# A change to a kernel

A Trainium2 kernel in Tile. Each change is traced through the code before it is run; then its result is given, and at the end why.

## The inputs

The reference program's inputs, by name, type and shape:

~~~text
x: float32 [32, 128, 128]
ctx_1024: float32 [32, 77, 128]
mask_1x1xSxS2_ik0: int32 [1, 1, 128, 77]
L0_xattn_W_q: float32 [128, 128]
L0_xattn_b_q: float32 [128]
L0_xattn_W_k: float32 [128, 128]
L0_xattn_b_k: float32 [128]
L0_xattn_W_v: float32 [128, 128]
L0_xattn_b_v: float32 [128]
L0_xattn_W_o: float32 [128, 128]
L0_xattn_b_o: float32 [128]
L0_ffn_Wp: float32 [128, 128]
L0_ffn_sim_matrix: float32 [8, 128]
L0_ffn_temperature: float32 []
L0_ffn_W1: float32 [8, 128, 512]
L0_ffn_b1: float32 [8, 512]
L0_ffn_W2: float32 [8, 512, 128]
L0_ffn_b2: float32 [8, 128]
~~~

## The kernel

This version passes the check below.

~~~python
import math
from contextlib import ExitStack
import concourse.bass as bass
import concourse.tile as tile
from concourse import mybir
from concourse.masks import make_identity
from concourse._compat import with_exitstack
F32 = mybir.dt.float32
I32 = mybir.dt.int32
U32 = mybir.dt.uint32
BF16 = mybir.dt.bfloat16
AF = mybir.ActivationFunctionType
ALU = mybir.AluOpType
AX = mybir.AxisListType
PSUM = bass.MemoryType.PSUM
P = 128
NB = 32
S = 128
SK = 77
D = 128
H = 16
DK = D // H
G = 4
J = H // G
E = 8
F = 512
FC = F // P
BB = 4
NBLK = NB // BB
TB = BB * S
W = 256
WH = W // P
LIST = NB * S
NT = (2 * NB * S + E * (W - 1)) // W
EARLY = 5
NT1 = -(-(2 * EARLY * TB - E * (W - 1)) // W)
NT2 = NT - NT1
ROW = D + 1
NPART = 3 * H
SCALE = 1.0 / math.sqrt(DK)
WCOLS = F + FC * D + FC + D
AHEAD = 3
ZR = 8
FAR = 1 << 20
EPS_LN = 1e-5
EPS_L2SQ = 1e-24
NEG = -3e38
@with_exitstack
def kernel_body(
    ctx: ExitStack,
    tc: tile.TileContext,
    x: bass.AP,
    ctxT_d: bass.AP,
    mask: bass.AP,
    wqT_d: bass.AP,
    bq_d: bass.AP,
    wkT_d: bass.AP,
    bk_d: bass.AP,
    wvT_d: bass.AP,
    bv_d: bass.AP,
    woT_d: bass.AP,
    bo_d: bass.AP,
    wpT_d: bass.AP,
    sim_d: bass.AP,
    temp_d: bass.AP,
    w1_d: bass.AP,
    b1T_d: bass.AP,
    w2_d: bass.AP,
    b2T_d: bass.AP,
    out: bass.AP,
):
    nc = tc.nc
    cpool = ctx.enter_context(tc.tile_pool(name="const", bufs=1))
    keep = ctx.enter_context(tc.tile_pool(name="keep", bufs=1))
    ctx.enter_context(tc.manual_schedule())
    def const_load(shape, src, name, eng):
        t = cpool.tile(shape, F32, name=name)
        eng.dma_start(out=t, in_=src)
        return t
    wkT = const_load([D, D], wkT_d, "wkT", nc.scalar)
    wqT = const_load([D, D], wqT_d, "wqT", nc.scalar)
    bk = const_load([D, 1], bk_d, "bk", nc.scalar)
    mask_sb = cpool.tile([S, SK], I32, name="mask_sb")
    nc.scalar.dma_start(out=mask_sb, in_=mask)
    bq = const_load([D, 1], bq_d, "bq", nc.scalar)
    x2, ctxT = [], []
    def load_block():
        i = len(x2)
        x2.append(keep.tile([S, BB, D], F32, name=f"x2_{i}"))
        nc.sync.dma_start(
            out=x2[i], in_=x[i * BB : (i + 1) * BB].rearrange("b s d -> s b d")
        )
        ctxT.append(cpool.tile([D, BB * SK], F32, name=f"ctxT{i}"))
        nc.sync.dma_start(out=ctxT[i], in_=ctxT_d[:, i * BB * SK : (i + 1) * BB * SK])
    load_block()
    load_block()
    wvT = const_load([D, D], wvT_d, "wvT", nc.sync)
    ident = cpool.tile([P, P], F32, name="ident")
    make_identity(nc, ident)
    neghalf = cpool.tile([P, 2 * BB], F32, name="neghalf")
    nc.gpsimd.memset(neghalf, -0.5)
    wo = cpool.tile([P, 2, D], F32, name="wo")
    nc.gpsimd.memset(wo, 0.0)
    ones_bf = cpool.tile([P, P], BF16, name="ones_bf")
    nc.gpsimd.memset(ones_bf, 1.0)
    before = cpool.tile([P, P], BF16, name="before")
    nc.gpsimd.affine_select(
        before, ones_bf, pattern=[[1, P]], compare_op=ALU.is_gt, fill=0.0,
        base=0, channel_multiplier=-1,
    )
    sel = cpool.tile([P, H, SK], BF16, name="sel")
    nc.gpsimd.memset(sel, 0.0)
    nc.gpsimd.affine_select(
        sel, sel, pattern=[[0, H], [-1, SK]], compare_op=ALU.not_equal, fill=1.0,
        base=-NPART, channel_multiplier=1,
    )
    seen = cpool.tile([S, SK], F32, name="seen")
    nc.vector.memset(seen, NEG)
    zeros = cpool.tile([S, SK], F32, name="zeros")
    nc.vector.memset(zeros, 0.0)
    ones_k = cpool.tile([SK, SK], F32, name="ones_k")
    nc.vector.memset(ones_k, 1.0)
    warm = cpool.tile([P, 1], F32, name="warm")
    nc.scalar.activation(warm, neghalf[:, 0:1], AF.Exp)
    ident_bf = cpool.tile([P, P], BF16, name="ident_bf")
    nc.vector.tensor_copy(ident_bf, ident)
    headmask = cpool.tile([P, J], F32, name="headmask")
    nc.vector.tensor_reduce(
        headmask,
        ident.rearrange("p (g j d) -> p j g d", g=G, j=J),
        AX.XY,
        ALU.add,
    )
    lower = cpool.tile([P, 1], F32, name="lower")
    nc.vector.tensor_reduce(
        lower,
        ident.rearrange("p (m h d) -> p h m d", m=H // 2, h=2)[:, 0],
        AX.XY,
        ALU.add,
    )
    upper = cpool.tile([P, 1], F32, name="upper")
    nc.vector.tensor_scalar(upper, lower, -1.0, 1.0, op0=ALU.mult, op1=ALU.add)
    hsel = cpool.tile([NPART, H], F32, name="hsel")
    nc.vector.tensor_reduce(
        hsel, ident[:NPART, :NPART].rearrange("p (a h) -> p h a", h=H), AX.X, ALU.add
    )
    bqs = cpool.tile([D, 1], F32, name="bqs")
    def iota(shape, pattern, name, base=0, channel=0):
        t = cpool.tile(shape, F32, name=name)
        nc.gpsimd.iota(
            t, pattern=pattern, base=base, channel_multiplier=channel,
            allow_small_or_imprecise_dtypes=True,
        )
        return t
    vblks = []
    def clear_values():
        v = cpool.tile([SK, BB, H, 4 * DK], F32, name=f"vblk{len(vblks)}")
        nc.gpsimd.memset(v, 0.0)
        fields = v.rearrange("k b (a c h) e -> k b a c h e", a=2, h=2)
        for a in range(2):
            for h in range(2):
                at0 = 2 * DK * h + DK * (1 - a)
                nc.gpsimd.memset(fields[:, :, a, :, h, at0 : at0 + DK], 1.0)
        vblks.append(v)
    top = keep.tile([P, NB, 2], F32, name="top")
    run = keep.tile([P, E], F32, name="run")
    lists = nc.dram_tensor("lists", (E * LIST, ROW), F32, kind="Internal").ap()
    wall = nc.dram_tensor("wall", (E, P, WCOLS), F32, kind="Internal").ap()
    both = nc.dram_tensor("both", (2 * NB * S, D), F32, kind="Internal").ap()
    def unordered(ins, group):
        tc.declare_no_dep(ins.ins, group=group, reason="rows differ")
        tc.add_to_no_dep_group(group, ins.ins)
    def beyond(ins):
        tc.declare_no_dep(ins.ins, group="first tiles", reason="slots behind theirs")
        tc.add_to_no_dep_group("later slots", ins.ins)
    def inverse_root(pool, out, v, tag):
        n = v.shape[-1]
        nc.gpsimd.tensor_tensor(out, v, neghalf[:, :n], ALU.pow)
        t = pool.tile([P, n], F32, tag=tag, name=tag)
        nc.gpsimd.tensor_tensor(t, out, out, ALU.mult)
        nc.gpsimd.tensor_tensor(t, t, v, ALU.mult)
        nc.gpsimd.tensor_scalar(t, t, -0.5, 1.5, op0=ALU.mult, op1=ALU.add)
        nc.gpsimd.tensor_tensor(out, out, t, ALU.mult)
    att = ExitStack()
    a1 = ctx.enter_context(tc.tile_pool(name="att1", bufs=1))
    p2 = ctx.enter_context(tc.tile_pool(name="att2", bufs=2))
    p3 = ctx.enter_context(tc.tile_pool(name="att3", bufs=3))
    psum = att.enter_context(tc.tile_pool(name="psum", bufs=1, space=PSUM))
    psA01 = psum.tile([P, 2, 512], F32, name="psA01")
    psA2 = psum.tile([P, 512], F32, name="psA2")
    psA3 = psum.tile([P, 512], F32, name="psA3")
    psB01 = psum.tile([P, 2, 512], F32, name="psB01")
    psB2 = psum.tile([P, 512], F32, name="psB2")
    psB3 = psum.tile([P, 512], F32, name="psB3")
    psA = [psA01[:, 0, :], psA01[:, 1, :], psA2, psA3]
    psB = [psB01[:, 0, :], psB01[:, 1, :], psB2, psB3]
    zrow = cpool.tile([P, ZR * ROW], F32, name="zrow")
    def clear(n):
        nc.sync.dma_start(
            out=lists[n * P * ZR : (n + 1) * P * ZR, :].rearrange("(p n) c -> p (n c)", n=ZR),
            in_=zrow,
        )
    made = {}
    def load_output():
        made["woT"] = const_load([D, D], woT_d, "woT", nc.sync)
        with nc.allow_non_contiguous_dma(reason="one column"):
            made["bv"] = const_load([D, 1], bv_d.rearrange("a d -> d a"), "bv", nc.sync)
        made["bo"] = const_load([1, D], bo_d, "bo", nc.sync)
        for n in range(H):
            a, m = divmod(n, H // 2)
            nc.sync.dma_start(
                out=wo[2 * DK * m + DK * a : 2 * DK * m + DK * (a + 1), a, :],
                in_=woT_d[n * DK : (n + 1) * DK, :],
            )
    def load_gate():
        made["wpT"] = const_load([D, D], wpT_d, "wpT", nc.sync)
        made["sim"] = const_load([E, D], sim_d, "sim", nc.sync)
        made["temp"] = const_load([P, 1], temp_d.to_broadcast([P, 1]), "temp", nc.sync)
        made["b2T"] = const_load([D, E], b2T_d, "b2T", nc.sync)
    def output_bias(bank):
        nc.tensor.matmul(bank[0:1, :D], made["bv"], made["woT"], start=True, stop=True)
        bsum = a1.tile([1, D], F32, name="bsum")
        nc.vector.tensor_tensor(bsum, bank[0:1, :D], made["bo"], ALU.add)
        bparts = a1.tile([1, 3, D], BF16, name="bparts")
        rest = a1.tile([1, D], F32, name="rest")
        nc.vector.tensor_copy(bparts[:, 0, :], bsum)
        nc.vector.tensor_tensor(rest, bsum, bparts[:, 0, :], ALU.subtract)
        nc.vector.tensor_copy(bparts[:, 1, :], rest)
        nc.vector.tensor_tensor(bparts[:, 2, :], rest, bparts[:, 1, :], ALU.subtract)
        bo3 = made["bo3"] = a1.tile([3, D], BF16, name="bo3")
        nc.sync.dma_start(out=bo3, in_=bparts.rearrange("a n d -> a (n d)"))
    def expert_bias(bank):
        nc.tensor.transpose(bank[:E, :D], made["b2T"], ident)
        made["b2"] = a1.tile([E, D], F32, name="b2")
        nc.vector.tensor_copy(made["b2"], bank[:E, :D])
    def lay_out(e):
        if e < E:
            nc.sync.dma_start(out=wall[e, :, :F], in_=w1_d[e])
            nc.sync.dma_start(
                out=wall[e, :, F : F + FC * D].rearrange("p (c d) -> p c d", c=FC),
                in_=w2_d[e].rearrange("(c p) d -> p c d", p=P),
            )
            return
        with nc.allow_non_contiguous_dma(reason="a few bytes a partition, once"):
            nc.sync.dma_start(
                out=wall[:, :, F + FC * D : F + FC * D + FC].rearrange("e p c -> p e c"),
                in_=b1T_d.rearrange("p (e c) -> p e c", e=E),
            )
        nc.sync.dma_start(
            out=wall[:, :, F + FC * D + FC :],
            in_=made["b2"].unsqueeze(1).to_broadcast([E, P, D]),
        )
    def similarities():
        sq = a1.tile([E, D], F32, name="simsq")
        nc.vector.tensor_tensor(sq, made["sim"], made["sim"], ALU.mult)
        sn = a1.tile([P, 1], F32, name="simnorm")
        nc.gpsimd.memset(sn, 1.0)
        nc.vector.tensor_reduce(sn[:E], sq, AX.X, ALU.add)
        nc.vector.tensor_scalar(sn[:E], sn[:E], EPS_L2SQ, None, op0=ALU.max)
        rn = a1.tile([P, 1], F32, name="simroot")
        inverse_root(a1, rn, sn, "simroot_t")
        made["simn"] = a1.tile([E, D], F32, name="simn")
        nc.vector.tensor_scalar(made["simn"], made["sim"], rn[:E], None, op0=ALU.mult)
        rtemp = made["rtemp"] = a1.tile([P, 1], F32, name="rtemp")
        nc.vector.reciprocal(rtemp, made["temp"])
    def turn_gate(bank):
        nc.tensor.transpose(bank[:, :E], made["simn"], ident[:E, :E])
        nc.tensor.transpose(bank[:, E : E + D], made["wpT"], ident)
        made["simT"] = a1.tile([D, E], F32, name="simT")
        nc.vector.tensor_copy(made["simT"], bank[:, :E])
        made["wp"] = a1.tile([D, D], F32, name="wp")
        nc.vector.tensor_copy(made["wp"], bank[:, E : E + D])
    def join_gate(bank):
        wps = made["wps"] = a1.tile([D, D + E], F32, name="wps")
        nc.vector.tensor_copy(wps[:, :D], made["wpT"])
        nc.tensor.matmul(bank[:, :E], made["wp"], made["simT"], start=True, stop=True)
        nc.vector.tensor_copy(wps[:, D:], bank[:, :E])
    mvs, inv, shift = {}, {}, {}
    def mv_of(k):
        if k not in mvs:
            mvs[k] = p2.tile([S, 2, BB, 2], F32, tag="mv", name="mv")
        return mvs[k]
    def stats(mv, src):
        st = p3.tile([S, nc.vector.BN_STATS_DIM], F32, tag="st", name="st")
        nc.vector.bn_stats(st, src)
        nc.vector.bn_aggr(mv, st)
    def stats1(i, b):
        stats(mv_of(i - 3)[:, 1, b, :], x2[i][:, b, :])
    def roots(k):
        lo, hi = (0 if k >= 0 else BB), (2 * BB if k + 3 < NBLK else BB)
        mv = mvs[k].rearrange("s a b c -> s (a b) c")
        ve = p2.tile([P, 2 * BB], F32, tag="ve", name="ve")
        rs = p2.tile([P, 2 * BB], F32, tag="rs", name="rs")
        sh = p2.tile([P, 2 * BB], F32, tag="sh", name="sh")
        cols = slice(lo, hi)
        nc.gpsimd.tensor_scalar(ve[:, cols], mv[:, cols, 1], EPS_LN, None, op0=ALU.add)
        inverse_root(p2, rs[:, cols], ve[:, cols], "rs_t")
        nc.gpsimd.tensor_tensor(sh[:, cols], mv[:, cols, 0], rs[:, cols], ALU.mult)
        nc.gpsimd.tensor_scalar(sh[:, cols], sh[:, cols], -1.0, None, op0=ALU.mult)
        inv[k], shift[k] = rs, sh
    def normed(dst, i, b, k, second):
        c = b + (0 if second else BB)
        nc.scalar.activation(
            dst, x2[i][:, b, :], AF.Identity,
            bias=shift[k][:, c : c + 1], scale=inv[k][:, c : c + 1],
        )
    xns, xnTs, qs, ks, kblks = {}, {}, {}, {}, {}
    def norm1(i):
        xns[i] = p2.tile([S, BB, D], F32, tag="xn", name="xn")
        for b in range(BB):
            normed(xns[i][:, b, :], i, b, i - 3, False)
    def turn1(i, bank):
        for b in range(BB):
            nc.tensor.transpose(bank[:, b * S : (b + 1) * S], xns[i][:, b, :], ident)
        xnTs[i] = p2.tile([D, TB], F32, tag="xnT", name="xnT")
        nc.scalar.copy(xnTs[i], bank)
    def project_q(i, bank):
        nc.tensor.matmul(bank, wqT, xnTs[i], start=True, stop=True)
        qs[i] = p2.tile([D, TB], F32, tag="q", name="q")
        nc.scalar.activation(qs[i], bank, AF.Identity, bias=bqs, scale=SCALE)
    def project_k(i, bank):
        nc.tensor.matmul(bank[:, : BB * SK], wkT, ctxT[i], start=True, stop=True)
        ks[i] = p2.tile([D, BB, SK], F32, tag="k", name="k")
        nc.scalar.activation(
            ks[i].rearrange("d b k -> d (b k)"), bank[:, : BB * SK], AF.Identity, bias=bk
        )
    def spread_k(i):
        kblks[i] = p2.tile([D, BB, J, SK], F32, tag="kblk", name="kblk")
        for j in range(J):
            nc.scalar.activation(
                kblks[i][:, :, j, :], ks[i], AF.Copy, scale=headmask[:, j : j + 1]
            )
    def project_v(i, bank):
        for b in range(BB):
            nc.tensor.matmul(
                bank[:SK, b * D : (b + 1) * D], ctxT[i][:, b * SK : (b + 1) * SK], wvT,
                start=True, stop=True,
            )
        src = bank[:SK].rearrange("k (b a c h d) -> k b a c h d", b=BB, a=2, h=2, d=DK)
        dst = vblks[i % 2].rearrange("k b (a c h) e -> k b a c h e", a=2, h=2)
        for a in range(2):
            for h in range(2):
                at0 = 2 * DK * h + DK * a
                nc.scalar.copy(
                    dst[:, :, a, :, h, at0 : at0 + DK], src[:, :, a, :, h, :]
                )
    mxs, parts, pTs, cTs, sums = {}, {}, {}, {}, {}
    def maxima(t):
        i, b = divmod(t, BB)
        for g in range(G):
            nc.tensor.matmul(
                psA[g][:, : J * SK], ident_bf, maskq.rearrange("s j k -> s (j k)"),
                start=True, stop=False,
            )
        for g in range(G):
            rows = slice(32 * g, 32 * g + 32)
            nc.tensor.matmul(
                psA[g][:, : J * SK],
                qs[i][rows, b * S : (b + 1) * S],
                kblks[i][rows, b].rearrange("d j k -> d (j k)"),
                start=False, stop=True,
            )
        mxs[t] = p3.tile([S, H], F32, tag="mx", name="mx")
        nc.vector.tensor_reduce(
            mxs[t][:, : 2 * J].rearrange("s (g j) -> s g j", g=2),
            psA01[:, :, : J * SK].rearrange("s g (j k) -> s g j k", j=J),
            AX.X, ALU.max,
        )
        for g in (2, 3):
            nc.vector.tensor_reduce(
                mxs[t][:, g * J : (g + 1) * J],
                psA[g][:, : J * SK].rearrange("s (j k) -> s j k", j=J),
                AX.X, ALU.max,
            )
    def split(t):
        p = p3.tile([S, 3, H], BF16, tag="parts", name="parts")
        r = p3.tile([S, H], F32, tag="rest", name="rest_m")
        nc.gpsimd.tensor_copy(p[:, 0, :], mxs[t])
        nc.gpsimd.tensor_tensor(r, mxs[t], p[:, 0, :], ALU.subtract)
        nc.gpsimd.tensor_copy(p[:, 1, :], r)
        nc.gpsimd.tensor_tensor(p[:, 2, :], r, p[:, 1, :], ALU.subtract)
        parts[t] = p
    def turn_parts(t):
        nc.tensor.matmul(
            psA[3][:NPART, :S], parts[t].rearrange("s n h -> s (n h)"), ident_bf,
            start=True, stop=True,
        )
        nc.scalar.copy(adds[t % 3][:NPART], psA[3][:NPART, :S])
    def exponentials(t):
        i, b = divmod(t, BB)
        for j in range(J):
            for g in range(G):
                rows = slice(32 * g, 32 * g + 32)
                nc.tensor.matmul(
                    psB[g][:SK, j * S : (j + 1) * S],
                    kblks[i][rows, b, j, :],
                    qs[i][rows, b * S : (b + 1) * S],
                    start=(j == 0), stop=False,
                )
        for g in range(G):
            for j in range(J):
                nc.tensor.matmul(
                    psB[g][:SK, j * S : (j + 1) * S], sel[: NPART + SK, g * J + j, :],
                    adds[t % 3], start=False, stop=(j == J - 1),
                )
        pTs[t] = p2.tile([SK, H, S], F32, tag="pT", name="pT")
        nc.scalar.activation(
            pTs[t][:, : 2 * J, :].rearrange("k (g j) s -> k g (j s)", g=2),
            psB01[:SK], AF.Exp,
        )
        for g in (2, 3):
            nc.scalar.activation(
                pTs[t][:, g * J : (g + 1) * J, :].rearrange("k j s -> k (j s)"),
                psB[g][:SK], AF.Exp,
            )
    def context(t):
        i, b = divmod(t, BB)
        pc = psB[0][:, : 2 * S].rearrange("p (a s) -> p a s", a=2)
        for a in range(2):
            for h in range(2):
                for c in range(4):
                    n = a * (H // 2) + 2 * c + h
                    sums[t] = nc.tensor.matmul(
                        pc[32 * c : 32 * c + 32, a, :], vblks[i % 2][:, b, n, :],
                        pTs[t][:, n, :], start=(h == 0), stop=(h == 1),
                    )
        dn = p2.tile([P, S], F32, tag="dn", name="dn")
        nc.scalar.activation(dn, pc[:, 0, :], AF.Copy, scale=upper)
        nc.vector.scalar_tensor_tensor(
            dn, pc[:, 1, :], lower, dn, op0=ALU.mult, op1=ALU.add
        )
        nc.vector.reciprocal(dn, dn)
        rd = p2.tile([P, S], F32, tag="rd", name="rd")
        nc.vector.stream_shuffle(rd, dn, [p ^ DK for p in range(32)])
        cTs[t] = p2.tile([P, 2, S], F32, tag="cT", name="cT")
        nc.vector.tensor_tensor(
            cTs[t], pc, rd.unsqueeze(1).to_broadcast([P, 2, S]), ALU.mult
        )
    def output(t):
        i, b = divmod(t, BB)
        po = psA[1][:, :D]
        nc.tensor.matmul(po, ones_bf[:3, :], made["bo3"], start=True, stop=False)
        for a in range(2):
            nc.tensor.matmul(
                po, cTs[t][:, a, :], wo[:, a, :], start=False, stop=(a == 1)
            )
        nc.vector.tensor_tensor(x2[i][:, b, :], po, x2[i][:, b, :], ALU.add)
        stats(mv_of(i)[:, 0, b, :], x2[i][:, b, :])
    rows, xn2Ts, nsqs, gates, hots, picks, places, slots = ({} for _ in range(8))
    def norm2(k):
        rows[k] = p2.tile([P, 2, BB, ROW], F32, tag="rows", name="rows")
        nc.gpsimd.iota(
            rows[k][:, :, :, D : D + 1].bitcast(I32),
            pattern=[[1, 2], [2 * S, BB], [0, 1]],
            base=2 * S * BB * k, channel_multiplier=2,
        )
        for b in range(BB):
            normed(rows[k][:, 0, b, :D], k, b, k, True)
        nc.scalar.copy(rows[k][:, 1, :, :D], rows[k][:, 0, :, :D])
    def turn2(k, bank):
        for b in range(BB):
            nc.tensor.transpose(bank[:, b * S : (b + 1) * S], rows[k][:, 0, b, :D], ident)
        xn2Ts[k] = p2.tile([D, TB], F32, tag="xn2T", name="xn2T")
        nc.scalar.copy(xn2Ts[k], bank)
    def project_gate(k, h, bank):
        if h == 0:
            nsqs[k] = p2.tile([P, BB], F32, tag="nsq", name="nsq")
            gates[k] = p2.tile([P, BB, E], F32, tag="gate", name="gate")
        pp = bank[:, : 2 * (D + E)].rearrange("s (b e) -> s b e", b=2)
        for b in range(2):
            c = 2 * h + b
            nc.tensor.matmul(
                pp[:, b, :], xn2Ts[k][:, c * S : (c + 1) * S], made["wps"], start=True, stop=True
            )
        for b in range(2):
            junk = p2.tile([S, D], F32, tag="junk", name="junk")
            nc.scalar.activation(
                junk, pp[:, b, :D], AF.Square,
                accum_out=nsqs[k][:, 2 * h + b : 2 * h + b + 1],
            )
        nc.vector.tensor_copy(gates[k][:, 2 * h : 2 * h + 2, :], pp[:, :, D:])
    def gate_scale(k):
        nsq, gate = nsqs[k], gates[k]
        nc.gpsimd.tensor_scalar(nsq, nsq, EPS_L2SQ, None, op0=ALU.max)
        rn = p2.tile([P, BB], F32, tag="rn", name="rn")
        inverse_root(p2, rn, nsq, "rn_t")
        nc.gpsimd.tensor_scalar(rn, rn, made["rtemp"], None, op0=ALU.mult)
        nc.gpsimd.tensor_tensor(
            gate, gate, rn.unsqueeze(2).to_broadcast([P, BB, E]), ALU.mult
        )
    def choose(k):
        gate = gates[k]
        best = p2.tile([P, BB, E], F32, tag="best", name="best")
        at = p2.tile([P, BB, E], U32, tag="at", name="at")
        for b in range(BB):
            nc.vector.max(best[:, b, :], gate[:, b, :])
            nc.vector.max_index(at[:, b, :], best[:, b, :], gate[:, b, :])
        nc.vector.tensor_copy(top[:, k * BB : (k + 1) * BB, :], best[:, :, 0:2])
        atf = p2.tile([P, BB, 2], F32, tag="atf", name="atf")
        nc.vector.tensor_copy(atf, at[:, :, 0:2])
        hot = p2.tile([P, BB, 2, E], F32, tag="hot", name="hot")
        nc.vector.tensor_tensor(
            hot.rearrange("p b k e -> p (b k) e"),
            made["iota_e"].unsqueeze(1).to_broadcast([P, 2 * BB, E]),
            atf.rearrange("p b k -> p (b k)").unsqueeze(2).to_broadcast([P, 2 * BB, E]),
            ALU.is_equal,
        )
        pick = p2.tile([P, BB, E], BF16, tag="pick", name="pick")
        nc.vector.tensor_tensor(pick, hot[:, :, 0, :], hot[:, :, 1, :], ALU.max)
        hots[k], picks[k] = hot, pick
    def count(k, bank):
        pick = picks[k]
        before_ps, all_ps = bank[:, : BB * E], bank[:, 256 : 256 + E]
        nc.tensor.matmul(
            before_ps, before, pick.rearrange("p b e -> p (b e)"), start=True, stop=False
        )
        for b in range(BB - 1):
            nc.tensor.matmul(
                before_ps[:, (b + 1) * E :].rearrange("p (n e) -> p n e", e=E),
                ones_bf,
                pick[:, b : b + 1, :].to_broadcast([P, BB - 1 - b, E]),
                start=False, stop=(b == BB - 2),
            )
        for b in range(BB):
            nc.tensor.matmul(
                all_ps, ones_bf, pick[:, b, :], start=(b == 0), stop=(b == BB - 1)
            )
        places[k] = p2.tile([P, BB, E], F32, tag="place", name="place")
        nc.vector.tensor_tensor(
            places[k],
            before_ps.rearrange("p (b e) -> p b e", e=E),
            run.unsqueeze(1).to_broadcast([P, BB, E]),
            ALU.add,
        )
        nc.vector.tensor_tensor(run, all_ps, run, ALU.add)
    def slot_of(k):
        hot = hots[k]
        for n in range(2):
            nc.gpsimd.tensor_tensor(hot[:, :, n, :], hot[:, :, n, :], places[k], ALU.mult)
        slotf = p2.tile([P, BB, 2], F32, tag="slotf", name="slotf")
        nc.vector.tensor_reduce(
            slotf.rearrange("p b k -> p (b k)"),
            hot.rearrange("p b k e -> p (b k) e"), AX.X, ALU.add,
        )
        slots[k] = p2.tile([P, BB, 2], U32, tag="slot", name="slot")
        nc.vector.tensor_scalar(slots[k], slotf, float(FAR), None, op0=ALU.add)
    def send(k, lo, hi, after=None):
        for n in range(lo, hi):
            b, c = divmod(n, 2)
            ins = nc.gpsimd.indirect_dma_start(
                out=lists,
                out_offset=bass.IndirectOffsetOnAxis(ap=slots[k][:, b, c : c + 1], axis=0),
                in_=rows[k][:, c, b, :],
                in_offset=None,
                bounds_check=E * LIST - 1,
                oob_is_err=False,
            )
            unordered(ins, "lists")
            if k >= EARLY:
                beyond(ins)
            if after is not None and n == lo:
                tc.add_manual_dep(
                    ins.ins, after.ins.name,
                    mybir.DependencyInfo(
                        mybir.DependencyClass.Sync, mybir.DependencyReason.SCHED_ONLY
                    ),
                    reason="not beside the value product",
                )
    project_k(0, psB[2])
    nc.vector.tensor_scalar(bqs, bq, SCALE, None, op0=ALU.mult)
    for b in range(BB):
        stats1(0, b)
    roots(-3)
    spread_k(0)
    nc.vector.copy_predicated(seen, mask_sb, zeros)
    maskq = cpool.tile([S, J, SK], BF16, name="maskq")
    nc.vector.tensor_copy(maskq, seen.unsqueeze(1).to_broadcast([S, J, SK]))
    nc.tensor.transpose(psA[0][:SK, :S], seen, ident)
    seenT = a1.tile([SK, S], F32, name="seenT")
    nc.vector.tensor_copy(seenT, psA[0][:SK, :S])
    vis = a1.tile([SK, S], F32, name="vis")
    nc.vector.tensor_scalar(vis, seenT, -1.0, None, op0=ALU.is_ge)
    nc.tensor.matmul(psA[1][:SK, :S], ones_k, vis, start=True, stop=True)
    xns[0] = p2.tile([S, BB, D], F32, tag="xn", name="xn")
    for b in range(BB):
        nc.vector.tensor_scalar(
            xns[0][:, b, :], x2[0][:, b, :],
            inv[-3][:, BB + b : BB + b + 1], shift[-3][:, BB + b : BB + b + 1],
            op0=ALU.mult, op1=ALU.add,
        )
    turn1(0, psB[0])
    project_q(0, psB[1])
    nc.vector.tensor_scalar(
        sel[:NPART], hsel.unsqueeze(2).to_broadcast([NPART, H, SK]), -1.0, None,
        op0=ALU.mult,
    )
    nc.vector.reciprocal(vis, psA[1][:SK, :S])
    maskT = a1.tile([SK, S], BF16, name="maskT")
    nc.vector.scalar_tensor_tensor(
        maskT, vis, 0.0, seenT, op0=ALU.mult, op1=ALU.add
    )
    adds = []
    for n in range(3):
        m = a1.tile([NPART + SK, S], BF16, name=f"adds{n}")
        nc.sync.dma_start(out=m[NPART:], in_=maskT)
        adds.append(m)
    for b in range(BB):
        stats1(1, b)
    clear_values()
    project_v(0, psB[3])
    load_block()
    load_output()
    tb = ctx.enter_context(tc.tile_pool(name="tab", bufs=1))
    taken = tb.tile([P, E], F32, name="taken")
    upto = tb.tile([P, E, E], F32, name="upto")
    where, voids = [], []
    def set_up():
        made["iota_e"] = iota([P, E], [[1, E]], "iota_e")
        made["iota_t"] = iota([P, NT2], [[1, NT2]], "iota_t")
        made["iota_w"] = iota([P, WH], [[P, WH]], "iota_w", channel=1)
        made["begin"] = iota([P, E], [[LIST, E]], "begin", base=-FAR)
        nc.vector.tensor_copy(run, made["begin"])
        nc.vector.tensor_tensor(
            upto,
            made["iota_e"].unsqueeze(1).to_broadcast([P, E, E]),
            made["iota_e"].unsqueeze(2).to_broadcast([P, E, E]),
            ALU.is_le,
        )
    def table(name, nt, rest):
        def new(shape, what, dtype=F32):
            return tb.tile(shape, dtype, name=what + name)
        def by_tile(t):
            return t.unsqueeze(2).to_broadcast([P, nt, E])
        def by_expert(t):
            return t.unsqueeze(1).to_broadcast([P, nt, E])
        count = new([P, E], "count")
        nc.vector.tensor_tensor(count, run, made["begin"], ALU.subtract)
        yield
        whole_i = new([P, E], "whole_i", I32)
        nc.vector.tensor_scalar(
            whole_i, count, float(W - 1 if rest else 0), None, op0=ALU.add
        )
        yield
        nc.vector.tensor_scalar(
            whole_i, whole_i, int(math.log2(W)), None, op0=ALU.arith_shift_right
        )
        yield
        tiles = new([P, E], "tiles")
        nc.vector.tensor_copy(tiles, whole_i)
        yield
        if rest:
            nc.vector.tensor_tensor(tiles, tiles, taken, ALU.subtract)
            yield
        to = new([P, E, E], "to")
        nc.vector.tensor_tensor(
            to, upto, tiles.unsqueeze(1).to_broadcast([P, E, E]), ALU.mult
        )
        yield
        cum = new([P, E], "cum")
        nc.vector.tensor_reduce(cum, to, AX.X, ALU.add)
        yield
        past = new([P, nt, E], "past")
        nc.vector.tensor_tensor(
            past, by_expert(cum), by_tile(made["iota_t"][:, :nt]), ALU.is_le
        )
        yield
        of = new([P, nt], "of")
        nc.vector.tensor_reduce(of, past, AX.X, ALU.add)
        yield
        nc.vector.tensor_tensor(past, past, by_expert(tiles), ALU.mult)
        yield
        skip = new([P, nt], "skip")
        nc.vector.tensor_reduce(skip, past, AX.X, ALU.add)
        yield
        nc.vector.tensor_tensor(skip, made["iota_t"][:, :nt], skip, ALU.subtract)
        yield
        w = new([P, nt, 2], "where", I32)
        if rest:
            own = new([P, nt, E], "own")
            nc.vector.tensor_tensor(own, by_expert(made["iota_e"]), by_tile(of), ALU.is_equal)
            yield
            has = new([P, nt, E], "has")
            nc.vector.tensor_tensor(has, own, by_expert(count), ALU.mult)
            yield
            left = new([P, nt], "left")
            nc.vector.tensor_reduce(left, has, AX.X, ALU.add)
            yield
            nc.vector.tensor_tensor(own, own, by_expert(taken), ALU.mult)
            yield
            before_it = new([P, nt], "before_it")
            nc.vector.tensor_reduce(before_it, own, AX.X, ALU.add)
            yield
            nc.vector.tensor_tensor(skip, skip, before_it, ALU.add)
            yield
            nc.vector.scalar_tensor_tensor(
                skip, of, float(E), skip, op0=ALU.is_lt, op1=ALU.mult
            )
            yield
            nc.vector.tensor_scalar(of, of, float(E - 1), None, op0=ALU.min)
            yield
            nc.vector.scalar_tensor_tensor(
                left, skip, -float(W), left, op0=ALU.mult, op1=ALU.add
            )
            yield
        else:
            nc.vector.tensor_tensor(taken, cum, tiles, ALU.subtract)
            yield
            nc.vector.tensor_scalar(
                taken, taken, -1.0, float(nt), op0=ALU.mult, op1=ALU.add
            )
            yield
            nc.vector.tensor_scalar(taken, taken, 0.0, None, op0=ALU.max)
            yield
            nc.vector.tensor_tensor(taken, taken, tiles, ALU.min)
            yield
        nc.vector.tensor_copy(w[:, :, 0], of)
        yield
        nc.vector.tensor_scalar(skip, skip, float(W), None, op0=ALU.mult)
        yield
        nc.vector.scalar_tensor_tensor(
            w[:, :, 1], of, float(LIST), skip, op0=ALU.mult, op1=ALU.add
        )
        where.extend(w[:, t, :] for t in range(nt))
        yield
        if rest:
            void = new([P, nt, WH], "void")
            nc.vector.tensor_tensor(
                void,
                left.unsqueeze(2).to_broadcast([P, nt, WH]),
                made["iota_w"].unsqueeze(1).to_broadcast([P, nt, WH]),
                ALU.is_le,
            )
            yield
            voidi = new([P, nt, WH], "voidi", I32)
            nc.vector.tensor_scalar(voidi, void, float(FAR), None, op0=ALU.mult)
            voids.extend(voidi[:, t, :] for t in range(nt))
            yield
    def go_on(steps, n=None):
        for at, _ in enumerate(steps):
            if at + 1 == n:
                return
    w_pool = ctx.enter_context(tc.tile_pool(name="weights", bufs=AHEAD + 1))
    x_pool = ctx.enter_context(tc.tile_pool(name="slots", bufs=AHEAD + 1))
    h_pool = ctx.enter_context(tc.tile_pool(name="h", bufs=3))
    f3 = ctx.enter_context(tc.tile_pool(name="ffn3", bufs=3))
    y_pool = ctx.enter_context(tc.tile_pool(name="y", bufs=12))
    fetched, turned_rows, hidden, goes, ys = {}, {}, {}, {}, {}
    def fetch(t):
        e = nc.values_load(
            where[t][0:1, 0:1], engines=[mybir.EngineType.SP], min_val=0, max_val=E - 1
        )
        s0 = nc.values_load(
            where[t][0:1, 1:2], engines=[mybir.EngineType.SP],
            min_val=0, max_val=E * LIST - W,
        )
        xt = x_pool.tile([P, WH, ROW], F32, tag="xt", name="xt")
        ins = nc.sync.dma_start(
            out=xt, in_=lists[bass.ds(s0, W), :].rearrange("(h p) c -> p h c", p=P)
        )
        if t < NT1:
            tc.declare_no_dep(ins.ins, group="later slots", reason="slots before theirs")
            tc.add_to_no_dep_group("first tiles", ins.ins)
        w = w_pool.tile([P, WCOLS], F32, tag="w", name="w")
        nc.sync.dma_start(
            out=w, in_=wall[bass.ds(e, 1)].rearrange("a p c -> p (a c)")
        )
        fetched[t] = xt, w
    def turn(t):
        px = ps_x.tile([D, WH, P], F32, tag="px", name="px")
        for h in range(WH):
            nc.tensor.transpose(px[:, h, :], fetched[t][0][:, h, :D], ident)
        xT = f3.tile([D, W], F32, tag="xT", name="xT")
        nc.vector.tensor_copy(xT, px.rearrange("d h p -> d (h p)"))
        turned_rows[t] = xT
    def destination(t):
        to = y_pool.tile([P, WH], I32, tag="to", name="to")
        nc.vector.tensor_scalar(
            to, fetched[t][0][:, :, D].bitcast(I32), 2 * NB * S - 1, None,
            op0=ALU.bitwise_and,
        )
        if t >= NT1:
            nc.vector.tensor_tensor(to, to, voids[t - NT1], ALU.bitwise_or)
        goes[t] = to
    def first_product(t, c):
        w = fetched[t][1]
        ph = ps_h.tile([P, W], F32, tag="ph", name="ph")
        nc.tensor.matmul(
            ph, w[:, c * P : (c + 1) * P], turned_rows[t], start=True, stop=True
        )
        nc.scalar.activation(
            hidden[t][:, c, :], ph, AF.Gelu,
            bias=w[:, F + FC * D + c : F + FC * D + c + 1],
        )
    def second_product(t, h, c, py):
        w = fetched[t][1]
        nc.tensor.matmul(
            py[:, h, :],
            hidden[t][:, c, h * P : (h + 1) * P],
            w[:, F + c * D : F + (c + 1) * D],
            start=(c == 0), stop=(c == FC - 1),
        )
    def results(t, py):
        ys[t] = y_pool.tile([P, WH, D], F32, tag="y", name="y")
        nc.vector.tensor_tensor(
            ys[t], py,
            fetched[t][1][:, F + FC * D + FC :].unsqueeze(1).to_broadcast([P, WH, D]),
            ALU.add,
        )
    def scatter(t, h):
        ins = nc.gpsimd.indirect_dma_start(
            out=both,
            out_offset=bass.IndirectOffsetOnAxis(
                ap=goes[t][:, h : h + 1].bitcast(U32), axis=0
            ),
            in_=ys[t][:, h, :],
            in_offset=None,
            bounds_check=2 * NB * S - 1,
            oob_is_err=False,
        )
        unordered(ins, "both")
    table1 = table("1", NT1, False)
    table2 = table("2", NT2, True)
    for t in range(NB + 3):
        i, r = divmod(t, BB)
        k = i - 2
        def block(n):
            return 0 <= n < NBLK
        if r == 0 and block(k):
            norm2(k)
        if r == 1 and block(i + 1):
            norm1(i + 1)
        if r == 3 and block(i + 1):
            spread_k(i + 1)
        if r > 0 and block(k - 1):
            send(k - 1, 3 * (r - 1), min(3 * r, 8), sums.get(t - 3))
        if t < NB:
            maxima(t)
            split(t)
        if r == 0 and block(k - 1):
            slot_of(k - 1)
        if r in (1, 2) and block(i + 2):
            for b in (0, 1):
                stats1(i + 2, 2 * (r - 1) + b)
        if r == 2 and block(k):
            gate_scale(k)
        if r == 3:
            if i - 1 in mvs:
                roots(i - 1)
            if block(k):
                choose(k)
        if t > 0:
            for n in range(4 * t - 4, min(4 * t, E * LIST // (P * ZR))):
                clear(n)
        if 0 <= t - 1 < NB:
            exponentials(t - 1)
        if t == 0:
            roots(-2)
            clear_values()
            load_gate()
            load_block()
            nc.gpsimd.memset(zrow, 0.0)
        if t == 1:
            output_bias(psA2)
            load_block()
            set_up()
        if 2 <= t <= 4:
            load_block()
        if t == 3:
            expert_bias(psA2)
            similarities()
        if t == 4:
            turn_gate(psA2)
        if t == 5:
            join_gate(psA2)
        if 0 <= t - 9 <= E:
            lay_out(t - 9)
        if r == 0 and block(k):
            turn2(k, psA2)
        if r == 1 and block(k):
            project_gate(k, 0, psA2)
        if r == 2 and block(i + 1):
            project_q(i + 1, psA2)
        if 0 <= t - 3 < NB:
            output(t - 3)
        if t < NB:
            turn_parts(t)
        if 0 <= t - 2 < NB:
            context(t - 2)
        if r == 1 and block(i + 1):
            turn1(i + 1, psB2)
        if r == 1 and block(k):
            project_gate(k, 1, psB3)
        if r == 2 and block(i + 1):
            project_k(i + 1, psB2)
        if r == 3 and block(i + 1):
            project_v(i + 1, psB2)
        if r == 3 and block(k):
            count(k, psB3)
        if t >= (EARLY + 2) * BB:
            go_on(table1, 4)
    go_on(table1)
    for t in range(AHEAD):
        fetch(t)
    att.close()
    ps_x = ctx.enter_context(tc.tile_pool(name="ps_x", bufs=1, space=PSUM))
    ps_h = ctx.enter_context(tc.tile_pool(name="ps_h", bufs=4, space=PSUM))
    ps_y = ctx.enter_context(tc.tile_pool(name="ps_y", bufs=2, space=PSUM))
    ps_g = ctx.enter_context(tc.tile_pool(name="ps_g", bufs=1, space=PSUM))
    lent = ps_g.tile([P, 512], F32, name="lent")
    k = NBLK - 1
    turn(0)
    held = []
    for t in range(NT + 1):
        if t == 0:
            send(k - 2, 6, 8)
            roots(k)
            choose(k - 1)
        if t == 1:
            norm2(k)
            slot_of(k - 1)
        if t == 2:
            turn2(k, lent)
        if t == 3:
            project_gate(k, 0, lent)
        if t == 4:
            gate_scale(k)
        if 1 <= t <= 4:
            send(k - 1, 2 * t - 2, 2 * t)
        if t == 5:
            choose(k)
        if t == 6:
            slot_of(k)
        if 6 <= t <= 9:
            send(k, 2 * t - 12, 2 * t - 10)
        if t + AHEAD < NT:
            fetch(t + AHEAD)
        if t < NT:
            destination(t)
            hidden[t] = h_pool.tile([P, FC, W], F32, tag="hT", name="hT")
        if t > 0:
            py = ps_y.tile([P, WH, D], F32, tag="py", name="py")
        for c in range(FC):
            if t < NT:
                first_product(t, c)
            if c == 1 and t + 1 < NT:
                turn(t + 1)
            if t > 0:
                for n in range(c * WH, (c + 1) * WH):
                    second_product(t - 1, n // FC, n % FC, py)
        if t == 0:
            count(k - 1, lent)
        if t == 3:
            project_gate(k, 1, lent)
        if t == 5:
            count(k, lent)
        if t > 0:
            results(t - 1, py)
            held += [(t - 1, h) for h in range(WH)]
        if t == 5 or t > 9:
            for n in range(len(held) if t == NT else 2 + (t > 9 and t % 2)):
                if held:
                    scatter(*held.pop(0))
        if 6 <= t <= 9:
            go_on(table2, 9 if t < 9 else None)
    prob = keep.tile([P, 2, NB], F32, name="prob")
    nc.vector.tensor_tensor(prob[:, 1, :], top[:, :, 1], top[:, :, 0], ALU.subtract)
    nc.scalar.activation(prob[:, 1, :], prob[:, 1, :], AF.Exp)
    nc.vector.tensor_scalar(prob[:, 0, :], prob[:, 1, :], 1.0, None, op0=ALU.add)
    nc.vector.reciprocal(prob[:, 0, :], prob[:, 0, :])
    nc.vector.tensor_tensor(prob[:, 1, :], prob[:, 1, :], prob[:, 0, :], ALU.mult)
    for i in range(NBLK):
        yb = f3.tile([S, BB, 2, D], F32, tag="yb", name="yb")
        nc.sync.dma_start(
            out=yb.rearrange("p b k d -> p b (k d)"),
            in_=both[2 * TB * i : 2 * TB * (i + 1), :].rearrange(
                "(b p k) d -> p b (k d)", p=S, k=2
            ),
        )
        o = f3.tile([S, BB, D], F32, tag="o", name="o")
        for b in range(BB):
            n = i * BB + b
            nc.vector.scalar_tensor_tensor(
                o[:, b, :], yb[:, b, 0, :], prob[:, 0, n : n + 1], x2[i][:, b, :],
                op0=ALU.mult, op1=ALU.add,
            )
            nc.vector.scalar_tensor_tensor(
                o[:, b, :], yb[:, b, 1, :], prob[:, 1, n : n + 1], o[:, b, :],
                op0=ALU.mult, op1=ALU.add,
            )
        nc.scalar.dma_start(
            out=out[i * BB : (i + 1) * BB].rearrange("b s d -> s b d"), in_=o
        )
def kernel(**inputs):
    import numpy as _np
    import concourse.bacc as _bacc
    import concourse.tile as _tile
    from concourse import mybir as _mybir
    from concourse.bass_utils import run_bass_kernel_spmd as _run
    a = {k: _np.asarray(v) for k, v in inputs.items()}
    att, ffn = "L0_xattn_", "L0_ffn_"
    laid = {
        "x": a["x"],
        "ctxT": a["ctx_1024"].transpose(2, 0, 1).reshape(D, NB * SK),
        "mask": a["mask_1x1xSxS2_ik0"].reshape(S, SK),
        "wqT": a[att + "W_q"].T,
        "bq": a[att + "b_q"].reshape(D, 1),
        "wkT": a[att + "W_k"].T,
        "bk": a[att + "b_k"].reshape(D, 1),
        "wvT": a[att + "W_v"].T,
        "bv": a[att + "b_v"].reshape(1, D),
        "woT": a[att + "W_o"].T,
        "bo": a[att + "b_o"].reshape(1, D),
        "wpT": a[ffn + "Wp"].T,
        "sim": a[ffn + "sim_matrix"],
        "temp": a[ffn + "temperature"].reshape(1, 1),
        "w1": a[ffn + "W1"],
        "b1T": a[ffn + "b1"].reshape(E * FC, P).T,
        "w2": a[ffn + "W2"],
        "b2T": a[ffn + "b2"].T,
    }
    nc = _bacc.Bacc("TRN2", target_bir_lowering=False, num_devices=1)
    arrays, args = {}, []
    for name, v in laid.items():
        v = _np.ascontiguousarray(v)
        arrays[f"in_{name}_dram"] = v
        args.append(
            nc.dram_tensor(
                f"in_{name}_dram", v.shape, _mybir.dt.from_np(v.dtype), kind="ExternalInput"
            ).ap()
        )
    args.append(
        nc.dram_tensor("out_0_dram", (NB, S, D), _mybir.dt.float32, kind="ExternalOutput").ap()
    )
    with _tile.TileContext(nc) as tc:
        kernel_body(tc, *args)
    r = _run(nc, [arrays], core_ids=[0])
    return r.results[0]["out_0_dram"]
~~~

## The check

Each version is built for the chip and then run in the instruction-level simulator with its race detector on. The run must end, and the outputs must be finite and agree with the reference within bounds. A version can fail by a data race, a semaphore race, a deadlock, NaN or inf, wrong values, a read of memory that it has not written, or a refusal by the build. The simulator fills memory that was never written with NaN and refuses most reads of bytes that still belong to an earlier tile. Tile gives a tile its slot at its first write; tiles of one tag take their slots in the order in which the code first writes them, while other ready work may be reordered; a deadlock over slots is found when the kernel is built. The race detector takes semaphore waits and drains, with what follows from them, as order. Queue order serves between TensorE's matmuls and transposes, except in the row-tile case below; on another engine it does not order a compute instruction's write after an earlier compute instruction's read, whatever the distance. It also counts as data races, when nothing orders them, two engines on one PSUM bank and 32-partition quadrant, reads included; two matmuls from different row tiles of one tiling mode into one bank and quadrant; and two Pool instructions in which different Q7 cores both read or both write the same 16 partitions, the cores being counted from each operand's start partition. A wait on an engine's compute instruction covers its earlier compute instructions. Most reads of SBUF or PSUM bytes last written under another tensor's name are refused, padding included.

## Change 1, to the kernel above

~~~diff
--- before.py
+++ after.py
@@ -173,6 +173,15 @@
     def beyond(ins):
         tc.declare_no_dep(ins.ins, group="first tiles", reason="slots behind theirs")
         tc.add_to_no_dep_group("later slots", ins.ins)
+    def behind(ins, product):
+        if product is not None:
+            tc.add_manual_dep(
+                ins.ins, product.ins.name,
+                mybir.DependencyInfo(
+                    mybir.DependencyClass.Sync, mybir.DependencyReason.SCHED_ONLY
+                ),
+                reason="in step with TensorE",
+            )
     def inverse_root(pool, out, v, tag):
         n = v.shape[-1]
         nc.gpsimd.tensor_tensor(out, v, neghalf[:, :n], ALU.pow)
@@ -344,7 +353,7 @@
                 nc.scalar.copy(
                     dst[:, :, a, :, h, at0 : at0 + DK], src[:, :, a, :, h, :]
                 )
-    mxs, parts, pTs, cTs, sums = {}, {}, {}, {}, {}
+    mxs, parts, pTs, cTs, sums, quotients = ({} for _ in range(6))
     def maxima(t):
         i, b = divmod(t, BB)
         for g in range(G):
@@ -424,17 +433,22 @@
                         pc[32 * c : 32 * c + 32, a, :], vblks[i % 2][:, b, n, :],
                         pTs[t][:, n, :], start=(h == 0), stop=(h == 1),
                     )
+        cs = p2.tile([P, 2, S], F32, tag="cs", name="cs")
+        nc.scalar.copy(cs, pc)
         dn = p2.tile([P, S], F32, tag="dn", name="dn")
-        nc.scalar.activation(dn, pc[:, 0, :], AF.Copy, scale=upper)
+        nc.vector.tensor_scalar(dn, cs[:, 0, :], upper, None, op0=ALU.mult)
         nc.vector.scalar_tensor_tensor(
-            dn, pc[:, 1, :], lower, dn, op0=ALU.mult, op1=ALU.add
+            dn, cs[:, 1, :], lower, dn, op0=ALU.mult, op1=ALU.add
         )
         nc.vector.reciprocal(dn, dn)
+        quotients[t] = cs, dn
+    def divide(t):
+        cs, dn = quotients[t]
         rd = p2.tile([P, S], F32, tag="rd", name="rd")
         nc.vector.stream_shuffle(rd, dn, [p ^ DK for p in range(32)])
         cTs[t] = p2.tile([P, 2, S], F32, tag="cT", name="cT")
         nc.vector.tensor_tensor(
-            cTs[t], pc, rd.unsqueeze(1).to_broadcast([P, 2, S]), ALU.mult
+            cTs[t], cs, rd.unsqueeze(1).to_broadcast([P, 2, S]), ALU.mult
         )
     def output(t):
         i, b = divmod(t, BB)
@@ -558,14 +572,8 @@
             unordered(ins, "lists")
             if k >= EARLY:
                 beyond(ins)
-            if after is not None and n == lo:
-                tc.add_manual_dep(
-                    ins.ins, after.ins.name,
-                    mybir.DependencyInfo(
-                        mybir.DependencyClass.Sync, mybir.DependencyReason.SCHED_ONLY
-                    ),
-                    reason="not beside the value product",
-                )
+            if n == lo:
+                behind(ins, after)
     project_k(0, psB[2])
     nc.vector.tensor_scalar(bqs, bq, SCALE, None, op0=ALU.mult)
     for b in range(BB):
@@ -744,6 +752,7 @@
     h_pool = ctx.enter_context(tc.tile_pool(name="h", bufs=3))
     f3 = ctx.enter_context(tc.tile_pool(name="ffn3", bufs=3))
     y_pool = ctx.enter_context(tc.tile_pool(name="y", bufs=12))
+    l_pool = ctx.enter_context(tc.tile_pool(name="last", bufs=6))
     fetched, turned_rows, hidden, goes, ys = {}, {}, {}, {}, {}
     def fetch(t):
         e = nc.values_load(
@@ -793,7 +802,7 @@
         )
     def second_product(t, h, c, py):
         w = fetched[t][1]
-        nc.tensor.matmul(
+        return nc.tensor.matmul(
             py[:, h, :],
             hidden[t][:, c, h * P : (h + 1) * P],
             w[:, F + c * D : F + (c + 1) * D],
@@ -806,7 +815,7 @@
             fetched[t][1][:, F + FC * D + FC :].unsqueeze(1).to_broadcast([P, WH, D]),
             ALU.add,
         )
-    def scatter(t, h):
+    def scatter(t, h, after):
         ins = nc.gpsimd.indirect_dma_start(
             out=both,
             out_offset=bass.IndirectOffsetOnAxis(
@@ -818,6 +827,7 @@
             oob_is_err=False,
         )
         unordered(ins, "both")
+        behind(ins, after)
     table1 = table("1", NT1, False)
     table2 = table("2", NT2, True)
     for t in range(NB + 3):
@@ -896,6 +906,8 @@
             project_v(i + 1, psB2)
         if r == 3 and block(k):
             count(k, psB3)
+        if 0 <= t - 2 < NB:
+            divide(t - 2)
         if t >= (EARLY + 2) * BB:
             go_on(table1, 4)
     go_on(table1)
@@ -910,9 +922,10 @@
     k = NBLK - 1
     turn(0)
     held = []
+    last = None
     for t in range(NT + 1):
         if t == 0:
-            send(k - 2, 6, 8)
+            send(k - 2, 6, 8, sums[NB - 1])
             roots(k)
             choose(k - 1)
         if t == 1:
@@ -925,13 +938,13 @@
         if t == 4:
             gate_scale(k)
         if 1 <= t <= 4:
-            send(k - 1, 2 * t - 2, 2 * t)
+            send(k - 1, 2 * t - 2, 2 * t, last)
         if t == 5:
             choose(k)
         if t == 6:
             slot_of(k)
         if 6 <= t <= 9:
-            send(k, 2 * t - 12, 2 * t - 10)
+            send(k, 2 * t - 12, 2 * t - 10, last)
         if t + AHEAD < NT:
             fetch(t + AHEAD)
         if t < NT:
@@ -946,7 +959,7 @@
                 turn(t + 1)
             if t > 0:
                 for n in range(c * WH, (c + 1) * WH):
-                    second_product(t - 1, n // FC, n % FC, py)
+                    last = second_product(t - 1, n // FC, n % FC, py)
         if t == 0:
             count(k - 1, lent)
         if t == 3:
@@ -957,9 +970,9 @@
             results(t - 1, py)
             held += [(t - 1, h) for h in range(WH)]
         if t == 5 or t > 9:
-            for n in range(len(held) if t == NT else 2 + (t > 9 and t % 2)):
+            for n in range(len(held) if t == NT else 2 + (t > 9 and t % 3 > 0)):
                 if held:
-                    scatter(*held.pop(0))
+                    scatter(*held.pop(0), last if n == 0 else None)
         if 6 <= t <= 9:
             go_on(table2, 9 if t < 9 else None)
     prob = keep.tile([P, 2, NB], F32, name="prob")
@@ -968,27 +981,32 @@
     nc.vector.tensor_scalar(prob[:, 0, :], prob[:, 1, :], 1.0, None, op0=ALU.add)
     nc.vector.reciprocal(prob[:, 0, :], prob[:, 0, :])
     nc.vector.tensor_tensor(prob[:, 1, :], prob[:, 1, :], prob[:, 0, :], ALU.mult)
+    results_of = []
     for i in range(NBLK):
-        yb = f3.tile([S, BB, 2, D], F32, tag="yb", name="yb")
+        yb = l_pool.tile([S, BB, 2, D], F32, tag="yb", name="yb")
         nc.sync.dma_start(
             out=yb.rearrange("p b k d -> p b (k d)"),
             in_=both[2 * TB * i : 2 * TB * (i + 1), :].rearrange(
                 "(b p k) d -> p b (k d)", p=S, k=2
             ),
         )
-        o = f3.tile([S, BB, D], F32, tag="o", name="o")
+        results_of.append(yb)
+    for i in range(NBLK):
+        yb = results_of[i]
+        for b in range(BB):
+            n = i * BB + b
+            nc.scalar.activation(
+                yb[:, b, 0, :], yb[:, b, 0, :], AF.Copy, scale=prob[:, 0, n : n + 1]
+            )
         for b in range(BB):
             n = i * BB + b
             nc.vector.scalar_tensor_tensor(
-                o[:, b, :], yb[:, b, 0, :], prob[:, 0, n : n + 1], x2[i][:, b, :],
+                yb[:, b, 0, :], yb[:, b, 1, :], prob[:, 1, n : n + 1], yb[:, b, 0, :],
                 op0=ALU.mult, op1=ALU.add,
             )
-            nc.vector.scalar_tensor_tensor(
-                o[:, b, :], yb[:, b, 1, :], prob[:, 1, n : n + 1], o[:, b, :],
-                op0=ALU.mult, op1=ALU.add,
-            )
-        nc.scalar.dma_start(
-            out=out[i * BB : (i + 1) * BB].rearrange("b s d -> s b d"), in_=o
+        nc.vector.tensor_tensor(x2[i], x2[i], yb[:, :, 0, :], ALU.add)
+        nc.sync.dma_start(
+            out=out[i * BB : (i + 1) * BB].rearrange("b s d -> s b d"), in_=x2[i]
         )
 def kernel(**inputs):
     import numpy as _np
~~~

### Trace

1. Hunks in diff order.
 - `behind` is a new helper. It records a Sync manual dependency, or nothing for `None`.
 - `quotients` joins the dictionaries.
 - `context` copies `pc` (bank of `psB[0]`, 256 columns) to a new SBUF tile `cs` (tag "cs", 2 slots of 1024 B) on ScalarE. The sum `dn` now comes from `cs` on VectorE. The shuffle and product move to `divide`, which reads `cs`.
 - `send` uses `behind`.
 - `l_pool` has 6 slots.
 - `second_product` returns its matmul. `scatter` takes `after`.
 - `divide(t - 2)` is called after `count`.
 - `send` at t = 0, 1..4 and 6..9 gets a product. The scatter count rule changes to `t % 3 > 0`.
 - The tail loads all eight `yb` first, scales and adds in place, adds into `x2[i]`, and stores from SP.

2. `behind`: can the named product be missing? At t=0 `send(k - 2, 6, 8, sums[NB - 1])` needs `sums[31]`. `context(31)` ran at t=33 of a loop to 34, so it exists. At t=1, `last = None` still holds when `send(k - 1, 0, 2, last)` runs, because the products of t=1 come later; `if product is not None` closes that. At t=2 `last` is the matmul of tile 0. At t=6..9 it is a matmul of the previous trip. The arguments match the removed block, and `return nc.tensor.matmul(...)` supplies `.ins`, as `sums[t] = nc.tensor.matmul(` does.

3. Can these waits close a cycle? A send at trip t waits for TensorE of trip t-1, that is tile t-2. The last sends, at t=9, wait for tile 7. Tiles below `NT1` have loads exempted from later slots. NT1 = ceil((5120-2040)/256) = 13, and `fetch(13)` is written at t=10, after the sends. So tile 7 never needs a send of t=9. The Pool queue then holds `gate_scale` (t=4) written before that trip's send, behind sends that wait for tile 1 at most; `count(k, lent)` at t=5 needs only that work. Each edge points backward in the code.

4. Scatters: the first of a trip waits for `last` of the same trip, tile t-1, whose load precedes it. Do the 12 `y_pool` slots suffice? By t=4, 8 halves are held. t=5 gives 10 less 2 = 8. t=6..9 bring 16. At t=10, 18 less 3 = 15; t=11, 17-3 = 14; t=12, 16-2 = 14; thereafter the list falls by two every three trips. The worst `to` count: at t=9 one tile is scattered, and tiles 1 to 9 plus the new one are at most 10. At t=11, five halves are out, so `to` 2..11 are 10 tiles. Twelve slots cover it. At t=39 `len(held)` flushes; a nearly empty list is guarded by `if held:`. No half is dropped.

5. `context`: `nc.scalar.copy(cs, pc)` reads PSUM on ScalarE, both sides [128,2,128] float32, so legal. It is the only reader of `pc` now, and the next writer of that bank is `exponentials` of the next trip, on TensorE. Tile orders those by bank. `tensor_scalar(dn, cs[:, 0, :], upper, ...)` takes a [P,1] float32 scalar. Arithmetic: `upper*cs0 + lower*cs1`, as before.

6. `divide`: is `cs` or `dn` gone by then? `divide(t-2)` runs in the same trip as `context(t-2)`, before the next tile of either tag; two slots hold. `output(t-3)` at t=3 needs `cTs[0]`, written by `divide(0)` at t=2; at t=34 `output(31)` needs `divide(31)`, run at t=33. `context(t+2)` writes `cs` over that of t; Tile makes ScalarE wait for the VectorE reader, which stands earlier in the code. `rd` and `cT` keep their order. Each SBUF pair starts at partition 0, so the quadrant warning for VectorE does not arise.

7. Space, per partition, tiles rounded to 32 B.
 - const: weights, masks, eight `ctxT` (9984), `zrow` 4128, two `vblk` (16384) and the rest, about 41408.
 - keep: 16384 + 544 = 16928.
 - att1: 6848.
 - att2: one set is 31488 including `cs`; twice, 62976.
 - att3: 768.
 - tab: 288 + 1056 + 4064 = 5408.
 - weights: 4 x 4640 = 18560.
 - slots: 4 x 1056 = 4224.
 - h: 12288.
 - ffn3: `xT` alone, 3072.
 - y: 12 x 1056 = 12672.
 - last: 6 x 4096 = 24576.

 The sum is 209728. The Trainium skill's SBUF page gives 224 KiB less a 16 KiB scratch: 212992. About 3.2 KB remains; a few small constants kept by the builder would fit. The sum is close but under.

8. The tail: eight loads with six slots. Does load 6 wait for work behind it? `yb` 6 takes slot 0 at its first write, an SP DMA, after `yb` 0's readers are done. Those are ScalarE `AF.Copy` and VectorE additions, written later. On SP, load 6 stands before every store. Do the readers of `yb` 0 need anything from SP behind load 6? They need load 0, `prob` and `x2[0]`; the stores read `x2`, not `yb`. So ScalarE and VectorE finish block 0, the slot frees, load 6 goes, then 7 after block 1, then the stores. At build, "other ready work may be reordered", so block 0's readers may be placed while load 6 lacks a slot. The weights also have this shape: at t=1 `fetch(4)` takes `w` slot 0 before `results(0)` reads it. Seen from both the queue and the slots, there is no cycle.

9. Tail data. Loads of `both` are outside the "both" group, so each waits for the scatters. Values: `yb0 = yb0*prob0`, then `yb1*prob1 + yb0`, then `x2 + yb0`. That equals the former sum, up to rounding order. In-place use is element for element with identical patterns, so the warning on partly overlapping operands is not met. `yb[:, :, 0, :]` and `x2[i]` are both [128,4,128]. ScalarE to VectorE and VectorE to DMA orders are Tile's semaphores on tile accesses.

10. Is `x2[i]` still read when overwritten? Its last other readers are `norm2(7)` at t=1 of the second loop and the attention, all tracked by Tile and earlier. The store reads it after the addition, and nothing writes it again. Block 7's addition precedes its store.

11. Weighing: the tightest items are the space total, about 3.2 KB below the limit, and the six-slot tail. The riskiest new access is load 6 into slot 0, closed by `nc.vector.tensor_tensor(x2[i], x2[i], yb[:, :, 0, :], ALU.add)`, the last reader, which needs nothing from the waiting SP queue. No fault was met; the forecast is that the check passes.

Verdict before the run: it passes the check (chance of passing: 85 in 100).

### Result

The version passed the check.

## Why change 1 passed

A near version produced NaN or inf:

~~~text
NonfiniteError: both has 131072 nan elements, 100%
~~~

From that version to this one:

~~~diff
--- before.py
+++ after.py
@@ -976,37 +976,37 @@
         if 6 <= t <= 9:
             go_on(table2, 9 if t < 9 else None)
-        prob = keep.tile([P, 2, NB], F32, name="prob")
-        nc.vector.tensor_tensor(prob[:, 1, :], top[:, :, 1], top[:, :, 0], ALU.subtract)
-        nc.scalar.activation(prob[:, 1, :], prob[:, 1, :], AF.Exp)
-        nc.vector.tensor_scalar(prob[:, 0, :], prob[:, 1, :], 1.0, None, op0=ALU.add)
-        nc.vector.reciprocal(prob[:, 0, :], prob[:, 0, :])
-        nc.vector.tensor_tensor(prob[:, 1, :], prob[:, 1, :], prob[:, 0, :], ALU.mult)
-        results_of = []
-        for i in range(NBLK):
-            yb = l_pool.tile([S, BB, 2, D], F32, tag="yb", name="yb")
-            nc.sync.dma_start(
-                out=yb.rearrange("p b k d -> p b (k d)"),
-                in_=both[2 * TB * i : 2 * TB * (i + 1), :].rearrange(
-                    "(b p k) d -> p b (k d)", p=S, k=2
-                ),
-            )
-            results_of.append(yb)
-        for i in range(NBLK):
-            yb = results_of[i]
-            for b in range(BB):
-                n = i * BB + b
-                nc.scalar.activation(
-                    yb[:, b, 0, :], yb[:, b, 0, :], AF.Copy, scale=prob[:, 0, n : n + 1]
-                )
-            for b in range(BB):
-                n = i * BB + b
-                nc.vector.scalar_tensor_tensor(
-                    yb[:, b, 0, :], yb[:, b, 1, :], prob[:, 1, n : n + 1], yb[:, b, 0, :],
-                    op0=ALU.mult, op1=ALU.add,
-                )
-            nc.vector.tensor_tensor(x2[i], x2[i], yb[:, :, 0, :], ALU.add)
-            nc.sync.dma_start(
-                out=out[i * BB : (i + 1) * BB].rearrange("b s d -> s b d"), in_=x2[i]
-            )
+    prob = keep.tile([P, 2, NB], F32, name="prob")
+    nc.vector.tensor_tensor(prob[:, 1, :], top[:, :, 1], top[:, :, 0], ALU.subtract)
+    nc.scalar.activation(prob[:, 1, :], prob[:, 1, :], AF.Exp)
+    nc.vector.tensor_scalar(prob[:, 0, :], prob[:, 1, :], 1.0, None, op0=ALU.add)
+    nc.vector.reciprocal(prob[:, 0, :], prob[:, 0, :])
+    nc.vector.tensor_tensor(prob[:, 1, :], prob[:, 1, :], prob[:, 0, :], ALU.mult)
+    results_of = []
+    for i in range(NBLK):
+        yb = l_pool.tile([S, BB, 2, D], F32, tag="yb", name="yb")
+        nc.sync.dma_start(
+            out=yb.rearrange("p b k d -> p b (k d)"),
+            in_=both[2 * TB * i : 2 * TB * (i + 1), :].rearrange(
+                "(b p k) d -> p b (k d)", p=S, k=2
+            ),
+        )
+        results_of.append(yb)
+    for i in range(NBLK):
+        yb = results_of[i]
+        for b in range(BB):
+            n = i * BB + b
+            nc.scalar.activation(
+                yb[:, b, 0, :], yb[:, b, 0, :], AF.Copy, scale=prob[:, 0, n : n + 1]
+            )
+        for b in range(BB):
+            n = i * BB + b
+            nc.vector.scalar_tensor_tensor(
+                yb[:, b, 0, :], yb[:, b, 1, :], prob[:, 1, n : n + 1], yb[:, b, 0, :],
+                op0=ALU.mult, op1=ALU.add,
+            )
+        nc.vector.tensor_tensor(x2[i], x2[i], yb[:, :, 0, :], ALU.add)
+        nc.sync.dma_start(
+            out=out[i * BB : (i + 1) * BB].rearrange("b s d -> s b d"), in_=x2[i]
+        )
 def kernel(**inputs):
     import numpy as _np
~~~

What the near version broke is the place where the last stage stands. Every row of `both` is written only by `scatter`, first called at `t == 5`. The last scatters come at `t == NT`, where `len(held)` empties the list. `both` is an `Internal` DRAM tensor with no other writer. In this version `prob = keep.tile(...)` and both `for i in range(NBLK)` loops stand after `for t in range(NT + 1)`, so the loads follow every scatter in the code. They are in no no-dep group: `unordered(ins, "both")` frees only scatters from each other. The loads therefore wait for them.

The near version differs only in indentation: the stage lay inside the loop and ran at t=0, before any scatter had been written. Tile had no earlier writer to wait for. The message's 131072 elements are exactly one load: 2 * TB = 1024 rows of D = 128. That it was block 0 at t=0 is likely; the message does not name the load.

The deciding rule comes from the check above: memory never written holds NaN. Tile orders a read only after writes the code has already made. Behind the NaN, the near version would also have added into `x2[i]` on each of 40 trips (not run).

On a chip. No chip run of this version is shown, and a pass in the simulator leaves that open.

The trace in hindsight. Step 9 decided it: "Loads of `both` are outside the "both" group, so each waits for the scatters", together with step 4's full flush at t=39. Recounted and sound: NT1 = 13, the held halves 8, 8, 16, 15, 14, 14, at most 10 live `to` tiles, and the space total 209728 B of about 208 KiB. Step 7's room for the builder's own constants was a guess, and step 8's freedom from a slot cycle leaned on Tile's placement; the pass settles both for the build. Step 11 ranked load 6's slot as riskiest, though the near version failed at the place of the load, which step 9 covers only through the dependency.

To carry over. When a final stage is rewritten after a long loop, check its indentation and that every row it loads from an internal DRAM tensor has its writer earlier in the code and outside any no-dependency group with the load.
